# A change to a kernel

A Trainium2 kernel in Tile for eight cores. Each change is traced through the code before it is run; then its result is given, and at the end why.

## The inputs

From the reference program:

~~~python
kernel_name = 'mk_recurrent_d2_jaxref_r8_695a0a'
~~~

The reference program's inputs, by name, type and shape, before any split over the cores:

~~~text
L0_attn_x: bfloat16 [8, 512, 128]
L0_attn_Wq: bfloat16 [128, 128]
L0_attn_Wk: bfloat16 [128, 128]
L0_attn_Wv: bfloat16 [128, 128]
L0_attn_Wo: bfloat16 [128, 128]
L0_attn_bo: bfloat16 [128]
L0_attn_gamma: bfloat16 [128]
L0_attn_beta: bfloat16 [128]
L0_ffn_router_w: bfloat16 [8, 128]
L0_ffn_w1: bfloat16 [8, 512, 128]
L0_ffn_b1: bfloat16 [8, 512]
L0_ffn_w2: bfloat16 [8, 128, 512]
L0_ffn_b2: bfloat16 [8, 128]
L1_attn_Wqkv: bfloat16 [384, 128]
L1_attn_bqkv: bfloat16 [384]
L1_attn_Wd: bfloat16 [128, 128]
L1_attn_bd: bfloat16 [128]
L1_ffn_w_g: bfloat16 [128, 8]
L1_ffn_c_fc: bfloat16 [8, 128, 512]
L1_ffn_c_proj: bfloat16 [8, 512, 128]
~~~

## The kernel

This version passes the check below.

~~~python
import numpy as np
import concourse.bass as bass
import concourse.tile as tile
from concourse import mybir
from concourse.kernels.custom_comms.mesh import tile_mesh_allgather_device
f32 = mybir.dt.float32
f16 = mybir.dt.float16
b16 = mybir.dt.bfloat16
AF = mybir.ActivationFunctionType
ALU = mybir.AluOpType
AX = mybir.AxisListType
GROUPS = [list(range(8))]
CAP = 1280.0
BIG = -1.0e30
def input_shard_spec():
    return {"L0_attn_x": (("core_a", "core_b", "hbm"), None, None)}
def _consts(nc):
    import ml_dtypes
    p = np.arange(128)
    ident = np.eye(128, dtype=np.float32)
    mu = np.where(p[None, :] > p[:, None], BIG, 0.0).astype(np.float32)
    ms = np.where(p[None, :] <= p[:, None], BIG, 0.0).astype(np.float32)
    tri = (p[:, None] < p[None, :]).astype(np.float32)
    q = np.arange(32)
    mrep = np.tile(np.where(q[None, :] >= q[:, None], BIG, 0.0).astype(np.float32), (4, 16))
    irep = np.tile(np.eye(32, dtype=np.float32), (4, 16))
    ang = np.arange(512, dtype=np.float64).reshape(4, 128).T
    cs = np.stack([np.cos(ang), np.sin(ang)], 1).astype(np.float32).reshape(128, 8)
    rank = np.zeros((8, 128, 8), np.float32)
    for c in range(8):
        rank[c, :, :c] = 1.0
    b32 = np.concatenate([ident, cs], 1)
    bb = np.concatenate([ident, mu, ms, tri, mrep], 1).astype(ml_dtypes.bfloat16)
    bh = np.concatenate([ident, irep], 1).astype(np.float16)
    return (
        nc.inline_tensor(np.ascontiguousarray(b32), name="kc_b32"),
        nc.inline_tensor(np.ascontiguousarray(bb), name="kc_bb"),
        nc.inline_tensor(np.ascontiguousarray(bh), name="kc_bh"),
        nc.inline_tensor(rank, name="kc_rank"),
    )
def kernel(tc: tile.TileContext, ins: dict, outs: list) -> None:
    nc = tc.nc
    out = outs[0]
    pid = nc.sync.partition_id()
    b32_d, bb_d, bh_d, rank_d = _consts(nc)
    import contextlib
    with contextlib.ExitStack() as st:
        st.enter_context(nc.allow_low_precision(reason="fp16 and bf16 operands are chosen per stage"))
        cp = st.enter_context(tc.tile_pool(name="const", bufs=1))
        wp = st.enter_context(tc.tile_pool(name="work", bufs=2))
        ps = st.enter_context(tc.psum_pool(name="ps", bufs=2))
        def psum(tag, shape, dt=f32, bufs=2):
            return ps.tile(shape, dt, tag=tag, name=tag, bufs={"a": 2, "s2": 2, "c": 2}[tag])
        xb = cp.tile([128, 4, 128], b16, name="xb")
        nc.sync.dma_start(out=xb[:], in_=ins["L0_attn_x"][0].rearrange("(t p) d -> p t d", p=128))
        b32t = cp.tile([128, 136], f32, name="b32t")
        nc.scalar.dma_start(out=b32t[:], in_=b32_d[:, :])
        bbt = cp.tile([128, 1024], b16, name="bbt")
        nc.scalar.dma_start(out=bbt[:], in_=bb_d[:, :])
        bht = cp.tile([128, 640], f16, name="bht")
        id32 = b32t[:, 0:128]
        cosT = b32t[:, 128:132]
        sinT = b32t[:, 132:136]
        idb, mub, msb, trib = (bbt[:, 128 * i:128 * i + 128] for i in range(4))
        mrep = bbt[:, 512:1024]
        idh = bht[:, 0:128]
        irep = bht[:, 128:640]
        wA = cp.tile([128, 4, 128], b16, tag="wA", name="wA")
        for i, k in enumerate(("Wq", "Wv", "Wk", "Wo")):
            nc.sync.dma_start(out=wA[:, i], in_=ins["L0_attn_" + k][:, :])
        rw = cp.tile([8, 2, 128], b16, name="rw")
        nc.scalar.dma_start(out=rw[:, 0], in_=ins["L0_ffn_router_w"][:, :])
        nc.scalar.dma_start(out=rw[:, 1], in_=ins["L0_ffn_b2"][:, :])
        b1s = cp.tile([8, 512], b16, name="b1s")
        nc.scalar.dma_start(out=b1s[:], in_=ins["L0_ffn_b1"][:, :])
        w1s = cp.tile([128, 8, 4, 128], b16, tag="S1", name="w1s")
        w2s = cp.tile([128, 8, 512], b16, tag="G1", name="w2s")
        for e in range(0, 8, 2):
            nc.sync.dma_start(out=w1s[:, e:e + 2], in_=ins["L0_ffn_w1"][e:e + 2].rearrange("e (p c) d -> p e c d", c=4))
            nc.sync.dma_start(out=w2s[:, e:e + 2], in_=ins["L0_ffn_w2"][e:e + 2].rearrange("e d h -> d e h"))
        nc.sync.dma_start(out=bht[:], in_=bh_d[:, :])
        wqs = cp.tile([128, 4, 128], b16, name="wqs")
        nc.sync.dma_start(out=wqs[:, 0:3], in_=ins["L1_attn_Wqkv"].rearrange("(r p) d -> p r d", p=128))
        nc.sync.dma_start(out=wqs[:, 3], in_=ins["L1_attn_Wd"][:, :])
        cfc = cp.tile([128, 8, 512], b16, name="cfc")
        cpj = cp.tile([128, 8, 4, 128], b16, name="cpj")
        for e in range(0, 8, 4):
            nc.sync.dma_start(out=cfc[:, e:e + 4], in_=ins["L1_ffn_c_fc"][e:e + 4].rearrange("e d h -> d e h"))
            nc.sync.dma_start(out=cpj[:, e:e + 4], in_=ins["L1_ffn_c_proj"][e:e + 4].rearrange("e (p c) d -> p e c d", c=4))
        rmask = cp.tile([128, 8], f32, name="rmask")
        nc.sync.dma_start(out=rmask[:], in_=rank_d[bass.ds(pid, 1), :, :].rearrange("a p e -> (a p) e"))
        mhalf = cp.tile([128, 4], f32, name="mhalf")
        nc.gpsimd.memset(mhalf[:], -0.5)
        def layernorm(src, dst):
            stt = wp.tile([128, 4, 6], f32, tag="ln_st", name="ln_st")
            mv = wp.tile([128, 4, 2], f32, tag="ln_mv", name="ln_mv")
            rs = wp.tile([128, 4], f32, tag="ln_rs", name="ln_rs")
            rs2 = wp.tile([128, 4], f32, tag="ln_rs2", name="ln_rs2")
            for t in range(4):
                nc.vector.bn_stats(stt[:, t], src[:, t])
                nc.vector.bn_aggr(mv[:, t], stt[:, t])
            nc.vector.tensor_scalar(rs[:], mv[:, :, 1], 1e-5, None, op0=ALU.add)
            pw_ = nc.gpsimd.tensor_tensor(rs2[:], rs[:], mhalf[:], op=ALU.pow)
            for t in range(4):
                xl = nc.vector.tensor_scalar(dst[:, t], src[:, t], mv[:, t, 0:1], rs2[:, t:t + 1], op0=ALU.subtract, op1=ALU.mult)
            return pw_, xl
        def transpose4(src, n=4):
            p = psum("a", [128, 4, 128])
            for t in range(n):
                nc.tensor.transpose(p[:, t], src[:, t], id32)
            return p
        vec = cp.tile([128, 4, 128], b16, tag="vec", name="vec")
        for i, k in enumerate(("L0_attn_bo", "L0_attn_gamma", "L0_attn_beta", "L1_attn_bd")):
            nc.gpsimd.dma_start(out=vec[:, i], in_=ins[k][:].partition_broadcast(128))
        w32 = cp.tile([128, 4, 128], f32, tag="w32", name="w32")
        nc.scalar.copy(w32[:], wA[:])
        xn = cp.tile([128, 4, 128], f32, tag="xn", name="xn")
        pow0, xl0 = layernorm(xb, xn)
        with tc.issue_after(pow0.ins):
          bqkv = cp.tile([128, 384], b16, name="bqkv")
          nc.gpsimd.dma_start(out=bqkv[:], in_=ins["L1_attn_bqkv"][:].partition_broadcast(128))
          wg = cp.tile([128, 8], b16, name="wg")
          nc.gpsimd.dma_start(out=wg[:], in_=ins["L1_ffn_w_g"][:, :])
          oneb = cp.tile([128, 128], b16, name="oneb")
          nc.gpsimd.memset(oneb[:], 1.0)
          oneh = cp.tile([128, 2], f16, name="oneh")
          nc.gpsimd.memset(oneh[:], 1.0)
          rw32 = cp.tile([8, 2, 128], f32, tag="rw32", name="rw32")
          nc.gpsimd.tensor_copy(rw32[:], rw[:])
          vec32 = cp.tile([128, 4, 128], f32, name="vec32")
          nc.gpsimd.tensor_copy(vec32[:], vec[:])
          bqkv32 = cp.tile([128, 384], f32, name="bqkv32")
          nc.gpsimd.tensor_copy(bqkv32[:], bqkv[:])
          wg32 = cp.tile([128, 8], f32, name="wg32")
          nc.gpsimd.tensor_copy(wg32[:], wg[:])
          qaug = cp.tile([128, 4, 16, 32], f16, name="qaug")
          kaug = cp.tile([128, 4, 16, 32], f16, name="kaug")
          nc.gpsimd.memset(qaug[:], 0.0)
          nc.gpsimd.memset(kaug[:], 0.0)
          nc.gpsimd.memset(kaug[:, :, :, 8:9], 1.0)
          kT = [cp.tile([128, 4, 512], f16, name="kT%d" % g) for g in range(4)]
          for g in range(4):
            nc.gpsimd.memset(kT[g][:], 0.0)
          BD = [cp.tile([128, 16, 128], f16, name="BD%d" % g) for g in range(4)]
          for g in range(4):
              nc.gpsimd.memset(BD[g][:], 0.0)
        pT = transpose4(xn)
        xT32 = cp.tile([128, 512], f32, tag="xT32", name="xT32")
        xT16 = cp.tile([128, 512], f16, tag="xT16", name="xT16")
        nc.vector.tensor_copy(xT32[:], pT[:].rearrange("p t k -> p (t k)"))
        nc.scalar.copy(xT16[:], pT[:].rearrange("p t k -> p (t k)"))
        eq = cp.tile([128, 4, 128], f32, tag="eq", name="eq")
        vv = cp.tile([128, 4, 128], f32, tag="vv", name="vv")
        nmq = cp.tile([128, 4], f32, name="nmq")
        zq = cp.tile([128, 4], f32, name="zq")
        for tt in range(2):
            p = psum("a", [128, 2, 256])
            for u in range(2):
                t = 2 * tt + u
                nc.tensor.matmul(p[:, u], lhsT=xT32[:, 128 * t:128 * t + 128], rhs=w32[:, 0:2].rearrange("p a b -> p (a b)"), start=True, stop=True)
            nc.vector.tensor_reduce(nmq[:, 2 * tt:2 * tt + 2], p[:, :, 0:128], axis=AX.X, op=ALU.max, negate=True)
            for u in range(2):
                t = 2 * tt + u
                nc.scalar.activation(eq[:, t], p[:, u, 0:128], AF.Exp, bias=nmq[:, t:t + 1], accum_out=zq[:, t:t + 1])
            nc.vector.tensor_copy(vv[:, 2 * tt:2 * tt + 2], p[:, :, 128:256])
        pk = psum("a", [128, 512])
        nc.tensor.matmul(pk[:], lhsT=w32[:, 2], rhs=xT32[:], start=True, stop=True)
        nmk = cp.tile([128, 1], f32, name="nmk")
        zk = cp.tile([128, 1], f32, name="zk")
        nc.vector.tensor_reduce(nmk[:], pk[:], axis=AX.X, op=ALU.max, negate=True)
        ekT = cp.tile([128, 4, 128], f32, tag="ekT", name="ekT")
        exk = nc.scalar.activation(ekT[:].rearrange("p t k -> p (t k)"), pk[:], AF.Exp, bias=nmk[:], accum_out=zk[:])
        def router(xT, wr, nm, cw=None):
            pr = psum("a", [128, 4, 8])
            for t in range(4):
                nc.tensor.matmul(pr[:, t], lhsT=xT[:, 128 * t:128 * t + 128], rhs=wr, start=True, stop=True)
            lg = cp.tile([128, 4, 8], f32, name=nm + "lg")
            nc.vector.tensor_copy(lg[:], pr[:])
            top = cp.tile([128, 4, 8], f32, name=nm + "top")
            for t in range(4):
                nc.vector.max(out=top[:, t], in_=lg[:, t])
            oh = cp.tile([128, 4, 16], f32, name=nm + "oh")
            sel = cp.tile([128, 4, 8], f32, name=nm + "sel")
            if cw is None:
                cw = cp.tile([128, 4, 8], f32, name=nm + "cw")
            z = cp.tile([128, 2, 4], f32, name=nm + "z")
            nc.vector.tensor_tensor(z[:, 0], top[:, :, 0], top[:, :, 1], op=ALU.subtract)
            nc.scalar.activation(z[:, 0], z[:, 0], AF.Tanh, scale=0.5)
            nc.vector.tensor_tensor(oh[:, :, 0:8], lg[:], top[:, :, 0:1].to_broadcast([128, 4, 8]), op=ALU.is_ge)
            nc.vector.tensor_tensor(sel[:], lg[:], top[:, :, 1:2].to_broadcast([128, 4, 8]), op=ALU.is_ge)
            nc.vector.tensor_tensor(oh[:, :, 8:16], sel[:], oh[:, :, 0:8], op=ALU.subtract)
            nc.vector.tensor_scalar(z[:, 1], z[:, 0], -0.5, 0.5, op0=ALU.mult, op1=ALU.add)
            nc.vector.tensor_scalar(z[:, 0], z[:, 0], 0.5, 0.5, op0=ALU.mult, op1=ALU.add)
            nc.vector.tensor_tensor(cw[:], oh[:, :, 0:8], z[:, 0].unsqueeze(2).to_broadcast([128, 4, 8]), op=ALU.mult)
            nc.vector.tensor_tensor(sel[:], oh[:, :, 8:16], z[:, 1].unsqueeze(2).to_broadcast([128, 4, 8]), op=ALU.mult)
            nc.vector.tensor_tensor(cw[:], cw[:], sel[:], op=ALU.add)
            return cw, oh
        p = psum("a", [128, 8])
        nc.tensor.transpose(p[:], rw32[:, 0], id32[0:8, 0:8])
        rwT = cp.tile([128, 8], f32, name="rwT")
        nc.vector.tensor_copy(rwT[:], p[:])
        cw_0, _ = router(xT32, rwT[:], "r0")
        with tc.issue_after(xl0.ins):
          w1T = cp.tile([128, 8, 4, 128], b16, tag="G2", name="w1T")
          w2T = cp.tile([128, 8, 4, 128], b16, tag="G3", name="w2T")
          b1T = cp.tile([128, 4, 8], f32, name="b1T")
          pb = psum("c", [128, 4, 8], b16)
          for c in range(4):
              nc.tensor.transpose(pb[:, c], b1s[:].rearrange("e (p c) -> e c p", c=4)[:, c], idb[0:8, 0:8])
          nc.vector.tensor_copy(b1T[:], pb[:])
          for e in range(8):
              pa = psum("c", [128, 4, 128], b16)
              for c in range(4):
                  nc.tensor.transpose(pa[:, c], w1s[:, e, c], idb)
              nc.vector.tensor_copy(w1T[:, e], pa[:])
              pa = psum("c", [128, 4, 128], b16)
              for c in range(4):
                  nc.tensor.transpose(pa[:, c], w2s[:, e].rearrange("d (p c) -> d c p", c=4)[:, c], idb)
              nc.scalar.copy(w2T[:, e], pa[:])
        p = transpose4(ekT)
        ek = cp.tile([128, 4, 128], f32, tag="ek", name="ek")
        nc.vector.tensor_copy(ek[:], p[:])
        p = transpose4(eq)
        eqT = cp.tile([128, 4, 128], f32, tag="eqT", name="eqT")
        nc.vector.tensor_copy(eqT[:], p[:])
        pc = psum("a", [128, 128])
        for t in range(4):
            nc.tensor.matmul(pc[:], lhsT=vv[:, t], rhs=ek[:, t], start=t == 0, stop=t == 3)
        ctT = cp.tile([128, 128], f32, name="ctT")
        nc.vector.tensor_copy(ctT[:], pc[:])
        rk = cp.tile([128, 1], f32, name="rk")
        nc.vector.reciprocal(rk[:], zk[:])
        rq = cp.tile([128, 4], f32, name="rq")
        nc.vector.reciprocal(rq[:], zq[:])
        pw = psum("a", [128, 128])
        nc.tensor.matmul(pw[:], lhsT=ctT[:], rhs=w32[:, 3], start=True, stop=True)
        cw0 = cp.tile([128, 128], f32, name="cw0")
        nc.vector.tensor_scalar(cw0[:], pw[:], rk[:], 128.0 ** -0.5, op0=ALU.mult, op1=ALU.mult)
        xnb = cp.tile([128, 4, 128], f32, tag="xnb", name="xnb")
        nc.gpsimd.tensor_tensor(xnb[:], xn[:], vec32[:, 0:1].to_broadcast([128, 4, 128]), op=ALU.add)
        po = psum("a", [128, 4, 128])
        s0 = cp.tile([128, 4, 128], f32, tag="s0", name="s0")
        for t in range(4):
            nc.tensor.matmul(po[:, t], lhsT=eqT[:, t], rhs=cw0[:], start=True, stop=True)
        for t in range(4):
            nc.vector.scalar_tensor_tensor(s0[:, t], po[:, t], rq[:, t:t + 1], xnb[:, t], op0=ALU.mult, op1=ALU.add)
        layernorm(s0, s0)
        nc.gpsimd.tensor_tensor(s0[:], s0[:], vec32[:, 1:2].to_broadcast([128, 4, 128]), op=ALU.mult)
        nc.gpsimd.tensor_tensor(s0[:], s0[:], vec32[:, 2:3].to_broadcast([128, 4, 128]), op=ALU.add)
        def moe(*args):
            for _ in moe_steps(*args):
                pass
        def moe_steps(xT, lhs1, bias, lhs2, cw, acc, es=range(8), tag1="c"):
            es = list(es)
            if bias is None:
                tmp8 = cp.tile([128, len(es), 512], f16, tag="S1" if tag1 == "c" else "x4", name="tmp8")
            hq = {}
            for k in range(len(es) + 1):
                if k < len(es):
                    e = es[k]
                    hs = []
                    for c2 in range(2):
                        sg = bias is None and tag1 == "c"
                        ph = [psum("c", [128, 512]) for u in range(2)] if sg else psum("s2", [128, 2, 512])
                        ph = [ph[u][:] if sg else ph[:, u] for u in range(2)]
                        for u in range(2):
                            nc.tensor.matmul(ph[u], lhsT=lhs1(e, 2 * c2 + u), rhs=xT[:], start=True, stop=True)
                        h = wp.tile([128, 2, 512], f16, tag="hh%d" % c2, name="hh%d" % c2)
                        for u in range(2):
                            if bias is not None:
                                last = nc.scalar.activation(h[:, u], ph[u], AF.Gelu, bias=bias[:, 2 * c2 + u, e:e + 1])
                            else:
                                last = nc.scalar.activation(h[:, u], ph[u], AF.Gelu)
                        hs += [h[:, 0], h[:, 1]]
                        yield last
                    hq[e] = hs
                if not k:
                    continue
                e = es[k - 1]
                hs = hq.pop(e)
                po = psum("a" if bias is None else "c", [128, 4, 128])
                for t in range(4):
                    for c in range(4):
                        nc.tensor.matmul(po[:, t], lhsT=hs[c][:, 128 * t:128 * t + 128], rhs=lhs2(e, c), start=c == 0, stop=c == 3)
                cwb = cw[:, :, e:e + 1].to_broadcast([128, 4, 128])
                if bias is not None:
                    for t in range(4):
                        nc.vector.scalar_tensor_tensor(acc[:, t], po[:, t], cw[:, t, e:e + 1], acc[:, t], op0=ALU.mult, op1=ALU.add)
                else:
                    tm = tmp8[:, k - 1].rearrange("p (t d) -> p t d", t=4)
                    nc.scalar.copy(tm, po[:])
                    if e == 0:
                        nc.gpsimd.tensor_tensor(acc[:], tm, cwb, op=ALU.mult)
                    else:
                        tmp = wp.tile([128, 4, 128], f32, tag="mtmp", name="mtmp")
                        nc.gpsimd.tensor_tensor(tmp[:], tm, cwb, op=ALU.mult)
                        nc.gpsimd.tensor_tensor(acc[:], acc[:], tmp[:], op=ALU.add)
                yield last
        acc0 = cp.tile([128, 4, 128], f32, tag="acc0", name="acc0")
        pcw = psum("a", [8, 4, 128])
        for t in range(4):
            nc.tensor.transpose(pcw[:, t], cw_0[:, t], id32)
        cwT = cp.tile([8, 4, 128], f32, tag="cwT", name="cwT")
        nc.vector.tensor_copy(cwT[:], pcw[:])
        pb2 = psum("a", [128, 4, 128])
        for t in range(4):
            nc.tensor.matmul(pb2[:, t], lhsT=cwT[:, t], rhs=rw32[:, 1], start=True, stop=True)
        nc.vector.tensor_copy(acc0[:], pb2[:])
        with tc.issue_after(exk.ins):
          moe(xT16, lambda e, c: w1T[:, e, c], b1T, lambda e, c: w2T[:, e, c], cw_0, acc0)
        u0 = cp.tile([128, 4, 128], f32, name="u0")
        th0 = cp.tile([128, 4, 128], f32, tag="g0th", name="th0")
        x1 = cp.tile([128, 4, 128], f32, name="x1")
        xn2 = cp.tile([128, 4, 128], f32, tag="xn", name="xn2")
        yT32 = cp.tile([128, 512], f32, tag="xT32", name="yT32")
        yT16 = cp.tile([128, 512], f16, tag="xT16", name="yT16")
        wqT = cp.tile([128, 3, 128], f16, name="wqT")
        wdT = cp.tile([128, 128], f16, name="wdT")
        pa = psum("c", [128, 4, 128], b16)
        for r in range(4):
            nc.tensor.transpose(pa[:, r], wqs[:, r], idb)
        nc.vector.tensor_copy(wqT[:], pa[:, 0:3])
        nc.vector.tensor_copy(wdT[:], pa[:, 3])
        qkv = cp.tile([128, 4, 384], f32, name="qkv")
        qk5 = qkv[:, :, 0:256].rearrange("p t (h d) -> p t h d", d=8)
        q4 = qkv[:, :, 0:128].rearrange("p t (h d) -> p t h d", d=8)
        k4 = qkv[:, :, 128:256].rearrange("p t (h d) -> p t h d", d=8)
        v4 = qkv[:, :, 256:384].rearrange("p t (h d) -> p t h d", d=8)
        stt = cp.tile([128, 4, 6], f32, name="st2")
        mv = cp.tile([128, 4, 2], f32, name="mv2")
        rs = cp.tile([128, 2, 4], f32, name="rs2")
        rt = cp.tile([128, 4, 4, 32], f32, name="rt")
        for hf in range(2):
            T = slice(2 * hf, 2 * hf + 2)
            nc.scalar.activation(th0[:, T], acc0[:, T], AF.Tanh, scale=0.5)
            nc.vector.tensor_tensor(u0[:, T], acc0[:, T], s0[:, T], op=ALU.mult)
            nc.vector.scalar_tensor_tensor(u0[:, T], th0[:, T], 1.0, u0[:, T], op0=ALU.add, op1=ALU.mult)
            nc.vector.scalar_tensor_tensor(x1[:, T], u0[:, T], 0.5, xb[:, T], op0=ALU.mult, op1=ALU.add)
            for t in range(2 * hf, 2 * hf + 2):
                nc.vector.bn_stats(stt[:, t], x1[:, t])
                nc.vector.bn_aggr(mv[:, t], stt[:, t])
            nc.vector.tensor_scalar(rs[:, 0, T], mv[:, T, 1], 1e-5, None, op0=ALU.add)
            nc.gpsimd.tensor_tensor(rs[:, 1, T], rs[:, 0, T], mhalf[:, T], op=ALU.pow)
        for hf in range(2):
            T = slice(2 * hf, 2 * hf + 2)
            C = slice(256 * hf, 256 * hf + 256)
            for t in range(2 * hf, 2 * hf + 2):
                nc.vector.tensor_scalar(xn2[:, t], x1[:, t], mv[:, t, 0:1], rs[:, 1, t:t + 1], op0=ALU.subtract, op1=ALU.mult)
            pT = psum("a", [128, 2, 128])
            for t in range(2):
                nc.tensor.transpose(pT[:, t], xn2[:, 2 * hf + t], id32)
            nc.scalar.copy(yT16[:, C], pT[:].rearrange("p t k -> p (t k)"))
            nc.scalar.copy(yT32[:, C], pT[:].rearrange("p t k -> p (t k)"))
        for hf in range(2):
            T = slice(2 * hf, 2 * hf + 2)
            p = psum("s2", [128, 2, 512])
            pv = [] if hf == 0 else pv
            for u in range(2):
                t = 2 * hf + u
                nc.tensor.matmul(p[:, u, 0:384], lhsT=yT16[:, 128 * t:128 * t + 128], rhs=wqT[:].rearrange("p a b -> p (a b)"), start=True, stop=True)
            nc.vector.tensor_tensor(qkv[:, T, 0:256], p[:, :, 0:256], bqkv32[:, 0:256].unsqueeze(1).to_broadcast([128, 2, 256]), op=ALU.add)
            pv.append(p)
            ra, rb, rc, rd = (rt[:, i, T] for i in range(4))
            cb = cosT[:, T].unsqueeze(2).to_broadcast([128, 2, 32])
            sb = sinT[:, T].unsqueeze(2).to_broadcast([128, 2, 32])
            nc.gpsimd.tensor_tensor(ra, qk5[:, T, :, 0], cb, op=ALU.mult)
            nc.vector.tensor_tensor(rb, qk5[:, T, :, 1], sb, op=ALU.mult)
            nc.gpsimd.tensor_tensor(rc, qk5[:, T, :, 1], cb, op=ALU.mult)
            nc.vector.tensor_tensor(rd, qk5[:, T, :, 0], sb, op=ALU.mult)
            nc.vector.tensor_tensor(qk5[:, T, :, 0], ra, rb, op=ALU.subtract)
            nc.vector.tensor_tensor(qk5[:, T, :, 1], rc, rd, op=ALU.add)
            nc.vector.tensor_scalar(qaug[:, T, :, 0:8], q4[:, T], 8.0 ** -0.5, None, op0=ALU.mult)
            nc.gpsimd.tensor_copy(kaug[:, T, :, 0:8], k4[:, T])
        qT = [cp.tile([128, 4, 128], f16, name="qT%d" % g) for g in range(4)]
        def qk_transpose(src, dst, g, eng):
            p = psum("a", [128, 4, 128], f16)
            for t in range(4):
                nc.tensor.transpose(p[:, t], src[:, t, 4 * g:4 * g + 4].rearrange("p h d -> p (h d)"), idh)
            if eng is nc.scalar:
                nc.scalar.copy(dst, p[:])
            else:
                eng.tensor_copy(dst[:], p[:])
        def operands(g):
            qk_transpose(qaug, qT[g], g, nc.vector)
            kp_ = wp.tile([128, 512], f16, tag="kp", name="kp_")
            qk_transpose(kaug, kp_[:].rearrange("p (t k) -> p t k", t=4), g, nc.scalar)
            for hh in range(4):
                eng = nc.gpsimd if hh == 3 else nc.vector
                eng.tensor_copy(kT[g][32 * hh:32 * hh + 32, hh], kp_[32 * hh:32 * hh + 32])
        operands(0)
        for hf in range(2):
            T = slice(2 * hf, 2 * hf + 2)
            nc.vector.tensor_tensor(qkv[:, T, 256:384], pv[hf][:, :, 256:384], bqkv32[:, 256:384].unsqueeze(1).to_broadcast([128, 2, 128]), op=ALU.add)
        acc1 = cp.tile([128, 4, 128], f32, name="acc1")
        cf4 = cfc[:].rearrange("d e (p c) -> d e c p", c=4)
        gelu_last = [None]
        NE = 5
        def moe1():
            hq = {}
            for k in range(NE, 9):
                if k < 8:
                    hs = []
                    for c2 in range(2):
                        ph = psum("s2", [128, 2, 512])
                        for u in range(2):
                            nc.tensor.matmul(ph[:, u], lhsT=cf4[:, k, 2 * c2 + u], rhs=yT16[:], start=True, stop=True)
                        h = wp.tile([128, 2, 512], f16, tag="hh%d" % c2, name="hh%d" % c2)
                        gelu_last[0] = nc.scalar.activation(h[:], ph[:], AF.Gelu)
                        hs += [h[:, 0], h[:, 1]]
                        yield
                    hq[k] = hs
                if k == NE:
                    continue
                hs = hq.pop(k - 1)
                po = psum("s2", [128, 2, 512])[:, 0].rearrange("p (t d) -> p t d", t=4)
                for t in range(4):
                    for c in range(4):
                        nc.tensor.matmul(po[:, t], lhsT=hs[c][:, 128 * t:128 * t + 128], rhs=cpj[:, k - 1, c], start=c == 0, stop=c == 3)
                cwb = cw_1[:, :, k - 1:k].to_broadcast([128, 4, 128])
                tm = wp.tile([128, 4, 128], f16, tag="mtm", name="mtm")
                nc.scalar.copy(tm[:], po)
                tmp = wp.tile([128, 4, 128], f32, tag="mtmp", name="mtmp")
                nc.gpsimd.tensor_tensor(tmp[:], tm[:], cwb, op=ALU.mult)
                nc.gpsimd.tensor_tensor(acc1[:], acc1[:], tmp[:], op=ALU.add)
                yield
        def ranks():
            _, oh = router(yT32, wg32[:], "r1", cw_1)
            ohb = cp.tile([128, 4, 16], b16, name="ohb")
            nc.vector.tensor_copy(ohb[:], oh[:])
            pn = psum("a", [128, 5, 16])
            for t in range(4):
                for u in range(t):
                    nc.tensor.matmul(pn[:, t], lhsT=oneb[:], rhs=ohb[:, u], start=u == 0, stop=False)
                nc.tensor.matmul(pn[:, t], lhsT=trib, rhs=ohb[:, t], start=t == 0, stop=True)
            for u in range(4):
                nc.tensor.matmul(pn[:, 4], lhsT=oneb[:], rhs=ohb[:, u], start=u == 0, stop=u == 3)
            rnk = cp.tile([128, 5, 16], f32, name="rnk")
            nc.vector.tensor_copy(rnk[:], pn[:])
            cnt = cp.tile([128, 8, 16], f32, name="cnt")
            mine = cp.tile([128, 16], f32, name="mine")
            nc.vector.tensor_copy(mine[:], rnk[:, 4])
            tile_mesh_allgather_device(tc, cnt[:], mine[:], "R p f -> S p R f", replica_groups=GROUPS)
            cm = cp.tile([128, 8, 16], f32, name="cm")
            nc.vector.tensor_tensor(cm[:], cnt[:], rmask[:].unsqueeze(2).to_broadcast([128, 8, 16]), op=ALU.mult)
            off = cp.tile([128, 16], f32, name="off")
            nc.vector.tensor_reduce(off[:], cm[:].rearrange("p r f -> p f r"), axis=AX.X, op=ALU.add)
            tot = cp.tile([128, 8], f32, name="tot")
            nc.vector.tensor_reduce(tot[:], cnt[:, :, 0:8].rearrange("p r f -> p f r"), axis=AX.X, op=ALU.add)
            nc.vector.tensor_tensor(off[:, 8:16], off[:, 8:16], tot[:], op=ALU.add)
            kp = cp.tile([128, 4, 16], f32, name="kp")
            nc.vector.tensor_tensor(kp[:], rnk[:, 0:4], off[:].unsqueeze(1).to_broadcast([128, 4, 16]), op=ALU.add)
            nc.vector.tensor_scalar(kp[:], kp[:], CAP, None, op0=ALU.is_lt)
            nc.vector.tensor_tensor(kp[:], kp[:], oh[:], op=ALU.mult)
            nc.vector.tensor_tensor(kp[:, :, 0:8], kp[:, :, 0:8], kp[:, :, 8:16], op=ALU.add)
            nc.vector.tensor_tensor(cw_1[:], cw_1[:], kp[:, :, 0:8], op=ALU.mult)
        negm = cp.tile([128, 4, 16], f32, name="negm")
        def rowmax(g):
            if g:
                operands(g)
            for t in range(4):
                if g > 0:
                    for hh in range(4):
                        p = psum("c", [128, 512])
                        nc.tensor.matmul(p[:, 0:128 * t + 128], lhsT=qT[g][:, t], rhs=kT[g][:, hh, 0:128 * t + 128], start=True, stop=False, skip_group_check=True)
                        mm = nc.tensor.matmul(p[:, 128 * t:128 * t + 128], lhsT=idb, rhs=mub, start=False, stop=True, skip_group_check=True)
                        nc.vector.tensor_reduce(negm[:, t, 4 * g + hh:4 * g + hh + 1], p[:, 0:128 * t + 128], axis=AX.X, op=ALU.max, negate=True)
                    yield mm
                    continue
                pp = [psum("s2", [128, 2, 512]) for _ in range(2)]
                for hh in range(4):
                    nc.tensor.matmul(pp[hh // 2][:, hh % 2, 0:128 * t + 128], lhsT=qT[g][:, t], rhs=kT[g][:, hh, 0:128 * t + 128], start=True, stop=False, skip_group_check=True)
                for hh in range(4):
                    mm = nc.tensor.matmul(pp[hh // 2][:, hh % 2, 128 * t:128 * t + 128], lhsT=idb, rhs=mub, start=False, stop=True, skip_group_check=True)
                for hp in range(2):
                    h0 = 4 * g + 2 * hp
                    nc.vector.tensor_reduce(negm[:, t, h0:h0 + 2], pp[hp][:, :, 0:128 * t + 128], axis=AX.X, op=ALU.max, negate=True)
                yield mm
            nc.vector.tensor_copy(qaug[:, :, 4 * g:4 * g + 4, 8], negm[:, :, 4 * g:4 * g + 4])
            qk_transpose(qaug, qT[g], g, nc.vector)
            dgp = wp.tile([128, 4, 4, 9], f32, tag="dgp", name="dgp")
            nc.vector.tensor_tensor(dgp[:], qaug[:, :, 4 * g:4 * g + 4, 0:9], kaug[:, :, 4 * g:4 * g + 4, 0:9], op=ALU.mult)
            nc.vector.tensor_reduce(dg[:, :, 4 * g:4 * g + 4], dgp[:], axis=AX.X, op=ALU.add)
            yield mm
        dg = cp.tile([128, 4, 16], f32, name="dg")
        cw_1 = cp.tile([128, 4, 8], f32, name="r1cw")
        early = moe_steps(yT16, lambda e, c: cf4[:, e, c], None, lambda e, c: cpj[:, e, c], cw_1, acc1, range(NE))
        for t, mm_last in enumerate(rowmax(0)):
            if t == 0:
                ranks()
            for _ in range(2 + t):
                gelu_last[0] = next(early, gelu_last[0])
        for gelu_last[0] in early:
            pass
        OFF = (0, 512, 896, 1152)
        ev = cp.tile([128, 4, 16, 8], f16, name="ev")
        ET = [cp.tile([128, 4, 1280], f16, tag="G%d" % g, name="ET%d" % g) for g in range(4)]
        CH = ((0, 8), (8, 4), (12, 4))
        A = [[cp.tile([128, CH[c][1], 8], f16, name="A%d_%d" % (c, I)) for I in range(4)] for c in range(3)]
        rz64 = [cp.tile([128, 4, 8], f32, name="rzs%d" % c) for c in range(2)]
        M64 = [cp.tile([128, 16, 64], f16, tag=("eq", "vv", "ekT", "ek")[g], name="M64_%d" % g) for g in range(4)]
        for g in range(4):
            for s_ in (1, 3):
                nc.gpsimd.memset(M64[g][32 * s_:32 * s_ + 32, :, 0:32], 0.0)
        QS = lambda s_: slice(32 * s_, 32 * s_ + 32)
        exl = [None]
        def exps(g):
            gs = slice(4 * g, 4 * g + 4)
            nc.scalar.activation(dg[:, :, gs], dg[:, :, gs], AF.Exp)
            for t in range(4):
                nc.gpsimd.tensor_tensor(ev[:, t, gs], v4[:, t, gs], dg[:, t, gs].unsqueeze(2).to_broadcast([128, 4, 8]), op=ALU.mult)
            for J in range(4):
                n = 512 - 128 * J
                pp = [psum("s2", [128, 2, 512]) for _ in range(2)]
                for hh in range(4):
                    nc.tensor.matmul(pp[hh // 2][:, hh % 2, 0:n], lhsT=kT[g][:, hh, 128 * J:128 * J + 128], rhs=qT[g][:, J:4].rearrange("p a b -> p (a b)"), start=True, stop=False, skip_group_check=True)
                for hh in range(4):
                    nc.tensor.matmul(pp[hh // 2][:, hh % 2, 0:128], lhsT=idb, rhs=msb, start=False, stop=True, skip_group_check=True)
                for hp in range(2):
                    exl[0] = nc.scalar.activation(ET[g][:, 2 * hp:2 * hp + 2, OFF[J]:OFF[J] + n], pp[hp][:, :, 0:n], AF.Exp)
                yield
        QMo = cp.tile([128, 4, 2, 16, 32], f16, tag="S1", name="QMo")
        def inverse(g):
            pz = psum("a", [128, 4, 4])
            for I in range(4):
                for hh in range(4):
                    for J in range(I + 1):
                        o = OFF[J] + 128 * (I - J)
                        nc.tensor.matmul(pz[:, I, hh:hh + 1], lhsT=ET[g][:, hh, o:o + 128], rhs=oneh[:, 0:1], start=J == 0, stop=J == I)
            rz = cp.tile([128, 4, 4], f32, name="rz%d" % g)
            nc.vector.tensor_tensor(rz[:], pz[:], dg[:, :, 4 * g:4 * g + 4], op=ALU.add)
            nc.vector.reciprocal(rz[:], rz[:])
            nc.gpsimd.tensor_scalar(rz64[g // 2][:, :, 4 * (g % 2):4 * (g % 2) + 4], rz[:], 64.0, None, op0=ALU.mult)
            yield
            pe_ = psum("a", [128, 4, 4, 32])
            for J in range(4):
                for s_ in range(4):
                    o = OFF[J] + 32 * s_
                    nc.tensor.matmul(pe_[QS(s_), J], lhsT=idh[QS(s_), QS(s_)], rhs=ET[g][QS(s_), :, o:o + 32], start=True, stop=True, skip_group_check=True)
            QM = cp.tile([128, 2, 16, 32], f16, tag=("eqT", "xnb", "w32", "cwT")[g], name="QM")
            nc.vector.tensor_tensor(QM[:, 0], pe_[:].rearrange("p a b i -> p (a b) i"), rz[:].rearrange("p a b -> p (a b)").unsqueeze(2).to_broadcast([128, 16, 32]), op=ALU.mult)
            nc.gpsimd.tensor_tensor(QMo[:, g, 1], QM[:, 0], irep.rearrange("p (a b) -> p a b", b=32), op=ALU.add)
            yield
            for k in range(5):
                Q = wp.tile([128, 16, 32], f16, tag="Q%d" % g, name="Q", bufs=1)
                nc.vector.transpose(Q[:].rearrange("p a b -> p (a b)"), QM[:, 0].rearrange("p a b -> p (a b)"))
                for s_ in range(4):
                    if s_ == 2 and g == 0:
                        nc.scalar.copy(BD[g][QS(s_), :, QS(s_)], Q[QS(s_)])
                        continue
                    eng = nc.gpsimd if s_ == 3 and g < 3 else nc.vector
                    eng.tensor_copy(BD[g][QS(s_), :, QS(s_)], Q[QS(s_)])
                yield
                if k < 4:
                    QN = QMo[:, g] if k % 2 == 0 else cp.tile([128, 2, 16, 32], f16, tag=("eqT", "xnb", "w32", "cwT")[g], name="QM")
                if k == 4:
                    MT = wp.tile([128, 16, 32], f16, tag="MT%d" % g, name="MT", bufs=1)
                lo, hi = (0 if k < 4 else 1), (2 if k else 1)
                for b in range(2):
                    fs = slice(8 * b, 8 * b + 8)
                    p = psum("ac"[b], [128, 8, 2, 32])
                    if k:
                        nc.tensor.matmul(p[:, :, 1], lhsT=idh, rhs=QM[:, 1, fs], start=True, stop=False, skip_group_check=True)
                    for f in range(8):
                        nc.tensor.matmul(p[:, f, lo:hi], lhsT=BD[g][:, 8 * b + f], rhs=QM[:, lo:hi, 8 * b + f], start=k == 0, stop=True, skip_group_check=True)
                    if k < 4:
                        nc.scalar.copy(QN[:, 0, fs], p[:, :, 0])
                    if k:
                        nc.scalar.copy(MT[:, fs] if k == 4 else QN[:, 1, fs], p[:, :, 1])
                QM = QN
                yield
            M = wp.tile([128, 16, 32], f16, tag="Q%d" % g, name="M", bufs=1)
            nc.vector.transpose(M[:].rearrange("p a b -> p (a b)"), MT[:].rearrange("p a b -> p (a b)"))
            (nc.vector if g > 1 else nc.gpsimd).tensor_tensor(M[:], M[:], rz[:].rearrange("p a b -> p (a b)").unsqueeze(2).to_broadcast([128, 16, 32]), op=ALU.mult)
            for s_ in (0, 2):
                nc.vector.tensor_copy(M64[g][QS(s_), :, 0:32], MT[QS(s_)])
            yield
            p = psum("a", [128, 16, 32])
            for s_ in (0, 2):
                for f in range(16):
                    nc.tensor.matmul(p[QS(s_ + 1), f], lhsT=ET[g][QS(s_), f % 4, OFF[f // 4] + 32 * s_ + 32:OFF[f // 4] + 32 * s_ + 64], rhs=M[QS(s_), f], start=True, stop=True, skip_group_check=True)
            U = wp.tile([128, 16, 32], f16, tag="U", name="U")
            nc.scalar.copy(U[QS(1)], p[QS(1)])
            nc.vector.tensor_copy(U[QS(3)], p[QS(3)])
            yield
            p = psum("a", [128, 16, 32])
            for s_ in (0, 2):
                for f in range(16):
                    nc.tensor.matmul(p[QS(s_), f], lhsT=U[QS(s_ + 1), f], rhs=MT[QS(s_ + 1), f], start=True, stop=True, skip_group_check=True)
            for s_ in (1, 3):
                nc.tensor.matmul(p[QS(s_)], lhsT=idh[QS(s_), QS(s_)], rhs=MT[QS(s_)], start=True, stop=True, skip_group_check=True)
            nc.scalar.copy(M64[g][:, :, 32:64], p[:])
            yield
        def chain(c):
            h0, n = CH[c]
            pt = psum("s2", [128, 2, 512])[:, 0, 0:64 * n].rearrange("p (i u h d) -> p i u h d", i=4, u=2, h=n)
            nc.vector.memset(pt, 0.0)
            et = lambda h: ET[(h0 + h) // 4][:, (h0 + h) % 4]
            rzc = rz64[h0 // 8][:, :, h0 % 8:h0 % 8 + n]
            for I in range(4):
                nc.tensor.matmul(pt[:, I, 0], lhsT=idh, rhs=ev[:, I, h0:h0 + n], start=False, stop=False, skip_group_check=True)
                for J in range(I):
                    for h in range(n):
                        o = OFF[J] + 128 * (I - J)
                        nc.tensor.matmul(pt[:, I, 0, h], lhsT=et(h)[:, o:o + 128], rhs=A[c][J][:, h], start=False, stop=J == I - 1, skip_group_check=True)
                Rt = wp.tile([128, n, 8], f16, tag="R%d" % c, name="R")
                for s_ in range(2):
                    rr = slice(64 * s_, 64 * s_ + 64)
                    if s_:
                        for h in range(n):
                            nc.tensor.matmul(pt[rr, I, 0, h], lhsT=et(h)[0:64, OFF[I] + 64:OFF[I] + 128], rhs=A[c][I][0:64, h], start=False, stop=True, skip_group_check=True)
                    nc.scalar.mul(Rt[rr], pt[rr, I, 0], 1.0 / 64)
                    yield
                    for h in range(n):
                        nc.tensor.matmul(pt[rr, I, 1, h], lhsT=M64[(h0 + h) // 4][rr, 4 * I + h % 4], rhs=Rt[rr, h], start=False, stop=True, skip_group_check=True)
                    nc.vector.tensor_tensor(A[c][I][rr], pt[rr, I, 1], rzc[rr, I].unsqueeze(2).to_broadcast([64, n, 8]), op=ALU.mult)
                    if s_:
                        finish(I)
                    yield
        E_ = mybir.EngineType
        AT = cp.tile([128, 4, 128], f16, name="AT")
        sg1 = cp.tile([128, 4, 128], f32, tag="acc0", name="sg1")
        c1 = cp.tile([128, 4, 128], f32, tag="s0", name="c1")
        g1 = cp.tile([128, 4, 128], f32, tag="g0th", name="g1")
        ob = cp.tile([128, 512], b16, name="ob")
        every = []
        solved = [0] * 4
        def silu1():
            with tc.issue_after(gelu_last[0].ins):
                nc.scalar.activation(sg1[:], acc1[:], AF.Tanh, scale=0.5)
                nc.gpsimd.tensor_scalar(sg1[:], sg1[:], 1.0, 0.5, op0=ALU.add, op1=ALU.mult)
                nc.gpsimd.tensor_tensor(sg1[:], sg1[:], acc1[:], op=ALU.mult)
                nc.gpsimd.tensor_tensor(c1[:], sg1[:], vec32[:, 3:4].to_broadcast([128, 4, 128]), op=ALU.mult)
                nc.gpsimd.tensor_tensor(c1[:], c1[:], x1[:], op=ALU.add)
        def finish(I):
            solved[I] += 1
            if solved[I] < 3:
                return
            p = psum("a", [128, 128], f16)
            for c, (h0, n) in enumerate(CH):
                nc.tensor.transpose(p[8 * h0:8 * h0 + 8 * n], A[c][I][:].rearrange("p h d -> p (h d)"), idh)
            nc.vector.tensor_copy(AT[:, I], p[:])
            p = psum("a", [128, 128])
            nc.tensor.matmul(p[:], lhsT=AT[:, I], rhs=wdT[:], start=True, stop=True)
            nc.vector.tensor_tensor(g1[:, I], sg1[:, I], p[:], op=ALU.mult)
            nc.vector.tensor_tensor(ob[:, 128 * I:128 * I + 128], g1[:, I], c1[:, I], op=ALU.add)
            t0, n = I, 1
            if not every:
                every.append(cp.tile([128, 4096], b16, tag="S1", name="every"))
            ev_ = every[0][:, 1024 * t0:1024 * I + 1024].rearrange("p (r f) -> p r f", r=8)
            tile_mesh_allgather_device(tc, ev_, ob[:, 128 * t0:128 * I + 128], "R p f -> S p R f", replica_groups=GROUPS)
            for h in range(2):
                for t in range(n):
                    eng = nc.sync if (h + t) % 2 == 0 else nc.scalar
                    eng.dma_start(out=out[4 * h:4 * h + 4, 128 * (t0 + t):128 * (t0 + t) + 128].rearrange("r p d -> p r d"), in_=ev_[:, 4 * h:4 * h + 4, 128 * t:128 * t + 128])
        def step(it, *a):
            try:
                next(it)
                return it
            except StopIteration:
                return None
        gl0 = gelu_last[0]
        with tc.issue_after(gl0.ins):
            done, live, ml, chains = set(), [], None, []
            exq, rmq = list(range(4)), [1, 2, 3]
            rm = ex = None
            started = set()
            ready = {0}
            while exq or rmq or rm or ex or live or ml or chains:
                if ex is None and exq and exq[0] in ready:
                    exg = exq.pop(0)
                    ex = exps(exg)
                if ex is not None:
                    ex = step(ex)
                    if ex is None:
                        live.append((exg, inverse(exg)))
                        if not exq:
                            ml = moe1()
                        else:
                            continue
                if rm is None and rmq:
                    rmg = rmq.pop(0)
                    rm = rowmax(rmg)
                if rm is not None:
                    rm = step(rm)
                    if rm is None:
                        ready.add(rmg)
                chains = [c for c in chains if step(c)]
                for g, it in list(live):
                    if step(it) is None:
                        live.remove((g, it))
                        done.add(g)
                        for c, (h0, n) in enumerate(CH):
                            if c not in started and {h0 // 4, (h0 + n - 1) // 4} <= done:
                                started.add(c)
                                chains.append(chain(c))
                for _ in range(2):
                    if ml is not None:
                        with tc.issue_after(exl[0].ins):
                            ml = step(ml)
                        if ml is None:
                            silu1()
~~~

## The check

Each version is built for the chip and then run in the instruction-level simulator with its race detector on. The run must end, and the outputs must be finite and agree with the reference within bounds. A version can fail by a data race, a semaphore race, a deadlock, NaN or inf, wrong values, a read of memory that it has not written, or a refusal by the build. The simulator fills memory that was never written with NaN and refuses most reads of bytes that still belong to an earlier tile. Tile gives a tile its slot at its first write; tiles of one tag take their slots in the order in which the code first writes them, while other ready work may be reordered; a deadlock over slots is found when the kernel is built. The race detector takes semaphore waits and drains, with what follows from them, as order. Queue order serves between TensorE's matmuls and transposes, except in the row-tile case below; on another engine it does not order a compute instruction's write after an earlier compute instruction's read, whatever the distance. It also counts as data races, when nothing orders them, two engines on one PSUM bank and 32-partition quadrant, reads included; two matmuls from different row tiles of one tiling mode into one bank and quadrant; and two Pool instructions in which different Q7 cores both read or both write the same 16 partitions, the cores being counted from each operand's start partition. A wait on an engine's compute instruction covers its earlier compute instructions. Most reads of SBUF or PSUM bytes last written under another tensor's name are refused, padding included.

## Change 1, to the kernel above

~~~diff
--- before.py
+++ after.py
@@ -485,7 +485,7 @@
         cw_1 = cp.tile([128, 4, 8], f32, name="r1cw")
         early = moe_steps(yT16, lambda e, c: cf4[:, e, c], None, lambda e, c: cpj[:, e, c], cw_1, acc1, range(NE))
         for t, mm_last in enumerate(rowmax(0)):
-            if t == 0:
+            if t == 2:
                 ranks()
             for _ in range(2 + t):
                 gelu_last[0] = next(early, gelu_last[0])
~~~

### Trace

1. The diff has one hunk. `if t == 0:` becomes `if t == 2:` in the loop over `rowmax(0)`, so `ranks()` is called later in the code. That moves the router matmuls (tag "a"), the `pn` matmuls (tag "a"), the first allgather, and every write of `cw_1`. No tag, shape or slot count is altered.

2. Does t reach 2, so that `ranks()` runs at all? In `rowmax(0)` the loop `for t in range(4)` takes the g == 0 branch and yields `mm` four times. After the `dgp` reduction there is a further `yield mm`. `enumerate` therefore gives t = 0, 1, 2, 3, 4, and `ranks()` is called once, at t = 2.

3. How far has `early` gone by then? The loop runs `for _ in range(2 + t): gelu_last[0] = next(early, gelu_last[0])`, after the `if`. It makes 2 calls at t = 0, 3 at t = 1, 4 at t = 2, 5 at t = 3 and 6 at t = 4. `early` is `moe_steps(..., None, ..., cw_1, acc1, range(NE))` with NE = 5. It yields 2 times for k = 0, 3 times for each of k = 1..4, and once for k = 5, which is 15 in all.

4. First trips by hand:
   - Call 1 (t = 0): k = 0, c2 = 0. It emits two matmuls into tag "c" and two Gelu activations into `hh0`.
   - Call 2 (t = 0): k = 0, c2 = 1, the same into `hh1`.
   - Call 3 (t = 1): `hq[0] = hs`, then `if not k: continue`, then k = 1, c2 = 0.
   - Call 4 (t = 1): k = 1, c2 = 1.
   - Call 5 (t = 1): `hq[1] = hs`, k is 1, `e = es[0]` = 0. The expert-0 output block is emitted.

5. What does call 5 read? It sets `cwb = cw[:, :, e:e + 1].to_broadcast([128, 4, 128])`, with `cw` being `cw_1`. It emits `nc.scalar.copy(tm, po[:])`, and, since e == 0, `nc.gpsimd.tensor_tensor(acc[:], tm, cwb, op=ALU.mult)`. So Pool reads `cw_1[:, :, 0:1]` in the t = 1 trip.

6. Who has written `cw_1` by then? It is made by `cw_1 = cp.tile([128, 4, 8], f32, name="r1cw")`, which only names it. Its writers are `nc.vector.tensor_tensor(cw[:], oh[:, :, 0:8], ...)` and the following add in `router`, reached through `_, oh = router(yT32, wg32[:], "r1", cw_1)` inside `ranks()`, and the final `nc.vector.tensor_tensor(cw_1[:], cw_1[:], kp[:, :, 0:8], op=ALU.mult)` there. No memset or DMA touches it. In the version before, `ranks()` came at t = 0, ahead of call 1. Now it comes after call 5.

7. Could scheduling put the writes first? Dependencies are taken from the order in which accesses are traced. The read comes first, so the later write in `router` stands as a write after a read and must follow it. No RAW edge from `router` to call 5 exists. The read thus precedes every write of the tile on every schedule. The tile has no slot from a first write at that point either, so the bytes under the name r1cw are unwritten.

8. Other places. Call 8 at t = 2 (expert 1) comes after `ranks()`, so its `cw_1` is the masked one. Calls 11, 14 and 15 follow too. Only expert 0's product is affected. The `ranks()` uses of tag "a" (`pr`, `pn`) are copied out by VectorE before the next tag "a" use needs their slot. The matmuls of `rowmax(0)` use tag "s2", while `early` uses "c" and "a". No slot cycle appears. The allgather still precedes the ones in `finish`.

9. If the unwritten read were let through, the bytes would be NaN fill or another tile's data; NaN would spread via `acc1` to `sg1` and the output. The read itself is met earlier than that. A refusal during the build, because the tile has no slot, is a lesser possibility.

10. Weighing: one fault, certain on every schedule, is the Pool read of `cw_1[:, :, 0:1]` at call 5 before any writer. The forecast is a failure by a read of memory never written, ranked above NaN reaching an output.

Verdict before the run: it reads memory that it has not written, or goes out of bounds (chance of passing: 2 in 100).

### Result

The version read memory that it had not written, or went out of bounds.

~~~text
concourse.bass_interp.WorkerFailure: Worker process crashed during simulation: 1 (exit code 1), 2 (exit code 1), 3 (exit code 1), 4 (exit code 1), 5 (exit code 1), 6 (exit code 1), 7 (exit code 1), 8 (exit code 1)
Worker 1 raised RuntimeError: Attempt to read data for sbuf tensor r1cw_821 (id: 115) accessed memory that's uninitialized
(The other workers' errors are in this exception's `raised`, and on stderr.)
~~~

## Trying a fix

Steps 5 to 7 of the trace found this fault: `r1cw_821` in the message is `cw_1`, whose expert-0 column call 5 reads in the t = 1 trip, before `ranks()` at t = 2. A repair must keep call 5 behind `ranks()`. Holding `early` to four calls before t = 2 keeps the later call.

~~~diff
--- before.py
+++ after.py
@@ -488,5 +488,5 @@
             if t == 2:
                 ranks()
-            for _ in range(2 + t):
+            for _ in range(2 + t - (t == 1)):
                 gelu_last[0] = next(early, gelu_last[0])
         for gelu_last[0] in early:
~~~

The trips now make 2, 2, 4, 5 and 6 calls. Calls 1 to 4 emit only the Gelu blocks of experts 0 and 1, and call 5 follows `ranks()` at t = 2, so it reads the masked `cw_1`. The 19 calls still exhaust the 15 yields. The order of tag "a" tiles changes, but each is copied out before its slot is needed. A fault hidden in the moved allgather is the remaining, small risk. Chance of passing: 92 in 100.

The patched version passed the check.

The run confirms that holding call 5 back to the t = 2 trip ends the refused read; the patched version was not run on a chip. The patch cures the fault and keeps `ranks()` at t = 2. It gives up one `early` call in the t = 1 trip, so calls 5, 9 and 14 each move to the next trip, and the other calls stay in theirs. `if t == 1:` with the old counts would also put `ranks()` before call 5, giving up part of the delay; no run tested that.

## Why change 1 failed

Tile takes dependencies from the traced order, so a read traced before every write of its tile gets no producer, and the later write must follow it. The rule comes from the code's order and the result. Before the change, `ranks()` at t = 0 stood ahead of the first `next(early, ...)`, which put the masked router weights in place before any expert's product.

On a chip (not run) expert 0 would be scaled by whatever SBUF held, and `acc1` feeds the output, so the result would be wrong there too.

The trace in hindsight. The forecast was right, and by the real cause. Steps 3 to 6 decided it, and they hold, as does the count of 15 yields (2 + 12 + 1). The call numbers of step 8 hold too: 8, 11, 14 and 15 are the products of experts 1, 2, 3 and 4.

The result settles step 9: the build went through and the simulator refused the read. The patched version passed with `ranks()` still at t = 2, which bears out that the order against call 5 was what mattered.

To carry over. When a call that fills a tile is moved later in a loop that also advances a generator, count the generator's yields up to the new place and check that none of them reads the tile first.
